# A change to a kernel

A Trainium2 kernel in Tile for eight cores. Each change is traced through the code before it is run; then its result is given, and at the end why.

## The inputs

From the reference program:

~~~python
kernel_name = 'mk_xattn_ffn_d1_seqx_r2_ea7b79'
~~~

The reference program's inputs, by name, type and shape, before any split over the cores:

~~~text
x: bfloat16 [32, 100, 512]
ctx_1024: bfloat16 [32, 722, 512]
L0_xattn_ln_g: bfloat16 [512]
L0_xattn_ln_b: bfloat16 [512]
L0_xattn_w_in: bfloat16 [1024, 512]
L0_xattn_wp_w1: bfloat16 [128, 256]
L0_xattn_wp_b1: bfloat16 [128]
L0_xattn_wp_ln_g: bfloat16 [128]
L0_xattn_wp_ln_b: bfloat16 [128]
L0_xattn_wp_w2: bfloat16 [3, 128]
L0_xattn_wp_b2: bfloat16 [3]
L0_xattn_w_out: bfloat16 [512, 1024]
L0_xattn_b_out: bfloat16 [512]
L0_ffn_W: bfloat16 [8, 512, 512]
L0_ffn_b: bfloat16 [8, 512]
L0_ffn_logits: bfloat16 [8]
L0_ffn_u: bfloat16 [8]
~~~

## The kernel

This version passes the check below.

~~~python
from contextlib import ExitStack
import concourse.bass as bass
import concourse.tile as tile
from concourse import mybir
from concourse.masks import make_identity
BF = mybir.dt.bfloat16
F32 = mybir.dt.float32
U32 = mybir.dt.uint32
AF = mybir.ActivationFunctionType
ALU = mybir.AluOpType
AX = mybir.AxisListType
NB, NQ, NM, D, H, HD = 4, 100, 722, 512, 8, 128
NT = 6
NQ_ALL, NM_ALL = 32 * NQ, 32 * NM
GROUPS = [list(range(8))]
EPS = 1e-5
def input_shard_spec():
    dim0 = (("core_a", "core_b", "hbm"), None, None)
    return {"x": dim0, "ctx_1024": dim0}
def kernel(tc, ins, outs):
    nc = tc.nc
    V, A, G, PE, SP = nc.vector, nc.scalar, nc.gpsimd, nc.tensor, nc.sync
    out = outs[0]
    rows = [min(128, NM - t * 128) for t in range(NT)]
    A.preload_act_table_set("natural_log_exp_and_others")
    with ExitStack() as st:
        cp = st.enter_context(tc.sbuf_pool(name="const", bufs=1))
        sm = st.enter_context(tc.sbuf_pool(name="small", bufs=4))
        kk = st.enter_context(tc.sbuf_pool(name="kk", bufs=2))
        c3 = st.enter_context(tc.sbuf_pool(name="ctxp", bufs=3))
        early = ExitStack()
        ep = early.enter_context(tc.sbuf_pool(name="early", bufs=1))
        wk = early.enter_context(tc.sbuf_pool(name="earlyw", bufs=2))
        kp = st.enter_context(tc.psum_pool(name="kp", bufs=3))
        tp = st.enter_context(tc.psum_pool(name="tp", bufs=2))
        mp = st.enter_context(tc.psum_pool(name="mp", bufs=3))
        st.enter_context(tc.manual_schedule(engines={mybir.EngineType.PE, mybir.EngineType.Pool, mybir.EngineType.DVE, mybir.EngineType.Activation}))
        xt = cp.tile([NQ + 1, NB, D], BF, name="xt")
        gb8 = cp.tile([8, 128], BF, name="gb8")
        ctx = [c3.tile([128, NT, D], BF, name=f"ctx{b}", tag="ctx") for b in range(NB)]
        win = ep.tile([128, H, D], BF, name="win")
        cin = ins["ctx_1024"]
        def load_ctx(b, lo, hi):
            t1 = min(hi, 5)
            SP.dma_start(
                out=ctx[b][:, lo:t1, :],
                in_=cin[b, lo * 128:t1 * 128, :].rearrange("(t p) d -> p t d", p=128),
            )
            if hi == 6:
                SP.dma_start(out=ctx[b][:rows[5], 5, :], in_=cin[b, 640:NM, :])
        wv = ins["L0_xattn_w_in"].rearrange("(h p) d -> p h d", p=128)
        A.dma_start(out=gb8[0:4, :], in_=ins["L0_xattn_ln_g"].rearrange("(k p) -> k p", p=128))
        A.dma_start(out=gb8[4:8, :], in_=ins["L0_xattn_ln_b"].rearrange("(k p) -> k p", p=128))
        load_ctx(0, 0, 3)
        SP.dma_start(out=win[:, 0:4, :], in_=wv[:, 0:4, :])
        SP.dma_start(out=win[:, 4:8, :], in_=wv[:, 4:8, :])
        load_ctx(0, 3, 6)
        SP.dma_start(out=xt[:NQ], in_=ins["x"].rearrange("b n d -> n b d"))
        uu = cp.tile([1, 8], BF, name="uu")
        lg = cp.tile([1, 8], BF, name="lg")
        A.dma_start(out=uu[:], in_=ins["L0_ffn_u"][:].unsqueeze(0))
        A.dma_start(out=lg[:], in_=ins["L0_ffn_logits"][:].unsqueeze(0))
        load_ctx(1, 0, 6)
        load_ctx(2, 0, 6)
        for b in range(NB):
            SP.dma_start(out=xt[NQ:NQ + 1, b, :], in_=ins["L0_xattn_b_out"][:].unsqueeze(0))
        w1n = cp.tile([128, 2, HD], BF, name="w1n")
        SP.dma_start(out=w1n[:], in_=ins["L0_xattn_wp_w1"].rearrange("j (c d) -> j c d", c=2))
        vecs = {}
        for nm, key in (("b1", "L0_xattn_wp_b1"), ("lng", "L0_xattn_wp_ln_g"), ("lnb", "L0_xattn_wp_ln_b")):
            vecs[nm] = cp.tile([8, HD], BF, name=nm)
            SP.dma_start(out=vecs[nm][:], in_=ins[key][:].partition_broadcast(8))
        w2 = cp.tile([8, 3, HD], BF, name="w2")
        SP.dma_start(out=w2[:], in_=ins["L0_xattn_wp_w2"][:, :].partition_broadcast(8))
        b2 = cp.tile([8, 3], BF, name="b2")
        SP.dma_start(out=b2[:], in_=ins["L0_xattn_wp_b2"][:].partition_broadcast(8))
        load_ctx(3, 0, 6)
        ident = cp.tile([128, 128], BF, name="ident")
        make_identity(nc, ident[:])
        epsc = cp.tile([128, 1], F32, name="epsc")
        G.memset(epsc[:], EPS)
        pay = cp.tile([128, 12], F32, name="pay")
        G.memset(pay[:], 0.0)
        ones8 = cp.tile([8, 128], F32, name="ones8")
        G.memset(ones8[:], 1.0)
        idx1 = cp.tile([128, NQ], BF, name="idx1")
        G.affine_select(out=idx1[:], in_=ident[:, :NQ], compare_op=ALU.not_equal, fill=1.0, base=-NQ,
                        pattern=[[0, NQ]], channel_multiplier=1)
        row1 = cp.tile([128, NQ], BF, name="row1")
        G.memset(row1[:], 0.0)
        G.memset(row1[0:1, :], 1.0)
        fb = cp.tile([128, D], BF, name="fb")
        G.memset(fb[:], 0.0)
        Rd = cp.tile([128, NB, H, NQ], BF, name="Rd")
        G.memset(Rd[:], 0.0)
        sT = [cp.tile([128, 128], BF, name=f"sT{i}") for i in range(4)]
        for i in range(4):
            G.memset(sT[i][:], 0.0)
        identf = cp.tile([128, 128], F32, name="identf")
        V.tensor_copy(identf[:], ident[:])
        offd = cp.tile([128, 128], F32, name="offd")
        V.tensor_scalar(offd[:], ident[:], -1.0, 1.0, ALU.mult, ALU.add)
        gbc = cp.tile([128, 8], F32, name="gbc")
        WT = cp.tile([128, 4, H * HD], BF, name="WT")
        cT = [cp.tile([128, 4, NM], BF, name=f"cT{b}", tag="cT", bufs=3) for b in range(NB)]
        cacc = cp.tile([128, 4, NB, 2], F32, name="cacc")
        QT = cp.tile([128, H, NB, NQ], BF, name="QT")
        qr = cp.tile([8, NB, NQ], BF, name="qr")
        Mb = [cp.tile([128, H, HD + 2], BF, name=f"Mb{b}") for b in range(NB)]
        woT = cp.tile([128, H, D], BF, name="woT")
        w1T = cp.tile([128, 2, HD], BF, name="w1T")
        wf = cp.tile([128, 4, D], BF, name="wf")
        cf = cp.tile([128, 8], F32, name="cf")
        prv = cp.tile([96, 132], F32, name="prv")
        sel = cp.tile([96, 8, 12], F32, name="sel")
        G.memset(sel[:], 0.0)
        G.affine_select(out=sel[:], in_=sel[:], compare_op=ALU.not_equal, fill=1.0, base=0,
                        pattern=[[-12, 8], [-1, 12]], channel_multiplier=1)
        sel12 = cp.tile([96, 12], F32, name="sel12")
        V.tensor_reduce(sel12[:], sel[:].rearrange("p r c -> p c r"), AX.X, ALU.add)
        xq = ep.tile([NQ, NB, D], BF, name="xq")
        xqT = ep.tile([128, 4, NB * NQ], BF, name="xqT")
        qc = ep.tile([NQ, NB, H, HD], BF, name="qc")
        cs = ep.tile([128, H, HD], BF, name="cs")
        crv = ep.tile([128, 8, HD], BF, name="crv")
        mvc = [cp.tile([128, NT, 2], F32, name=f"mvc{b}") for b in range(NB)]
        for b in range(NB):
            G.memset(mvc[b][:], 1.0)
        S = {}
        def one(shape, nm, dt=F32):
            return sm.tile(shape, dt, name=nm, bufs=1)
        def rs_act(r, v, P=128):
            A.activation(r, v, AF.Ln, bias=epsc[:P])
            A.activation(r, r, AF.Exp, scale=-0.5)
        def hs_1(key, bn, P, n, E):
            n2, t1, t2 = (one([128, n], f"{nm}{key}")[:P] for nm in ("hn", "ht", "hr"))
            mean, m2 = bn[:, :, 1], bn[:, :, 2]
            E.tensor_tensor(n2, mean, mean, ALU.mult)
            E.tensor_scalar(t1, m2, 1.0 / HD, None, ALU.mult)
            E.tensor_scalar(t2, m2, 2.0 / 127.0, 2.0, ALU.mult, ALU.min)
            E.tensor_tensor(n2, n2, t1, ALU.add)
            S["hs", key] = n2, t1, t2, m2
        def hs_act(key):
            n2, t1, _, m2 = S["hs", key]
            A.activation(n2, n2, AF.Ln, scale=float(HD))
            A.activation(t1, m2, AF.Ln, scale=1.0 / 127.0, bias=1.0)
            A.activation(n2, n2, AF.Exp, scale=-0.5)
            A.activation(t1, t1, AF.Exp, scale=-1.0)
        def hs_2(key, E, out):
            _, t1, t2, _ = S["hs", key]
            E.tensor_tensor(out, t2, t1, ALU.mult)
        def gb_stage():
            gbp = tp.tile([128, 8], BF, name="gbp", tag="tr")
            PE.transpose(gbp[:], gb8[:], ident[0:8, 0:8])
            V.tensor_copy(gbc[:], gbp[:])
        def w_stage(hf, k0, ev):
            ps = tp.tile([128, 2, 512], BF, name="wtp", tag="tr")
            for k in (k0, k0 + 1):
                for h in range(4):
                    PE.transpose(ps[:, k - k0, h * HD:(h + 1) * HD], win[:, hf * 4 + h, k * 128:(k + 1) * 128], ident[:])
            ev(WT[:, k0:k0 + 2, hf * 512:(hf + 1) * 512], ps[:])
        def ln_s(*tiles):
            bns = []
            for b, t in tiles:
                S["mv", b] = mvc[b]
                bns.append(sm.tile([128, 6], F32, name="bnc"))
                V.bn_stats(bns[-1][:rows[t]], ctx[b][:rows[t], t, :])
            for (b, t), bn in zip(tiles, bns):
                V.bn_aggr(mvc[b][:rows[t], t, :], bn[:rows[t]])
        def ln_r(b, g):
            r = one([128, 3], f"rc{b}{g}")
            rs_act(r[:], S["mv", b][:, 3 * g:3 * g + 3, 1])
            S["r", b, g] = r
        def ln_n(b, g, engines):
            r = S["r", b, g]
            nm = one([128, 3], f"nmc{b}{g}")
            V.scalar_tensor_tensor(nm[:], S["mv", b][:, 3 * g:3 * g + 3, 0], -1.0, r[:], ALU.mult, ALU.mult)
            for j in range(3):
                t = 3 * g + j
                p = rows[t]
                c = ctx[b][:p, t, :]
                if engines[j] is A:
                    A.activation(c, c, AF.Identity, bias=nm[:p, j:j + 1], scale=r[:p, j:j + 1])
                else:
                    engines[j].tensor_scalar(c, c, r[:p, j:j + 1], nm[:p, j:j + 1], ALU.mult, ALU.add)
        def c_T(b, g, ks=(0, 2)):
            ts = range(3 * g, 3 * g + 3)
            n = sum(rows[t] for t in ts)
            for k0 in ks:
                ps = tp.tile([128, 2, 384], BF, name="ctp", tag="tr")
                for k in (k0, k0 + 1):
                    for t in ts:
                        p, j = rows[t], t - 3 * g
                        PE.transpose(ps[:, k - k0, j * 128:j * 128 + p], ctx[b][:p, t, k * 128:(k + 1) * 128], ident[:p, :p])
                for k in (k0, k0 + 1):
                    A.activation(cT[b][:, k, g * 384:g * 384 + n], ps[:, k - k0, :n], AF.Identity,
                                 bias=gbc[:, 4 + k:5 + k], scale=gbc[:, k:k + 1], accum_out=cacc[:, k, b, g:g + 1])
        def x_1():
            mv = one([NQ, NB, 2], "mvx")
            bns = [sm.tile([NQ, 6], F32, name="bnx") for b in range(NB)]
            for b in range(NB):
                V.bn_stats(bns[b][:], xt[:NQ, b, :])
            for b in range(NB):
                V.bn_aggr(mv[:, b, :], bns[b][:])
            S["mvx"] = mv
        def x_2():
            r1 = one([NQ, NB], "r1")
            rs_act(r1[:], S["mvx"][:, :, 1], NQ)
            vv = one([NQ, NB], "vv")
            V.tensor_tensor(vv[:], r1[:], r1[:], ALU.mult)
            V.tensor_tensor(vv[:], vv[:], S["mvx"][:, :, 1], ALU.mult)
            S["r1"], S["vv"] = r1, vv
        def x_3():
            r2 = one([NQ, NB], "r2")
            rs_act(r2[:], S["vv"][:], NQ)
            V.tensor_tensor(r2[:], r2[:], S["r1"][:], ALU.mult)
            nmx = one([NQ, NB], "nmx")
            V.scalar_tensor_tensor(nmx[:], S["mvx"][:, :, 0], -1.0, r2[:], ALU.mult, ALU.mult)
            for b in range(NB):
                V.tensor_scalar(xq[:, b, :], xt[:NQ, b, :], r2[:, b:b + 1], nmx[:, b:b + 1], ALU.mult, ALU.add)
        def x_T():
            for k in range(4):
                ps = tp.tile([128, NB * NQ], BF, name="xtp", tag="tr")
                for b in range(NB):
                    PE.transpose(ps[:, b * NQ:(b + 1) * NQ], xq[:, b, k * 128:(k + 1) * 128], ident[:NQ, :NQ])
                A.activation(xqT[:, k, :], ps[:], AF.Identity, bias=gbc[:, 4 + k:5 + k], scale=gbc[:, k:k + 1],
                             accum_out=pay[:, k:k + 1])
        def proj(lhs, p, dst, bn, now, between=None):
            for hf in range(2):
                if hf and between:
                    between()
                ps = kp.tile([128, 512], F32, name="kps", tag="kps")
                for k in range(4):
                    PE.matmul(ps[:p], lhs[:, k, :], WT[:, k, hf * 512:(hf + 1) * 512], start=k == 0, stop=k == 3)
                A.copy(dst[:, hf * 4:hf * 4 + 4, :], ps[:p].rearrange("p (h d) -> p h d", h=4))
                if now:
                    f_stats(dst, bn, hf * 4, hf * 4 + 4)
        def f_stats(dst, bn, lo=0, hi=H):
            for h in range(lo, hi, 2):
                V.bn_stats(bn[:, h:h + 2, :].rearrange("p h s -> p (h s)"), dst[:, h:h + 2, :].rearrange("p h d -> p d h"))
        def q_proj(b):
            qb = wk.tile([NQ, H, HD], BF, name="qb", bufs=4)
            bn = wk.tile([NQ, H, 3], F32, name="bnq", bufs=4)
            proj(xqT[:, :, b * NQ:(b + 1) * NQ], NQ, qb[:], bn[:], False)
            S["q", b] = qb, bn
        def q_stats(b):
            qb, bn = S["q", b]
            f_stats(qb, bn)
            hs_1(f"q{b}", bn[:], NQ, H, G)
        def q_cen(b):
            qb, bn = S["q", b]
            G.tensor_tensor(qc[:, b], qb[:], bn[:, :, 1:2].to_broadcast([NQ, H, HD]), ALU.subtract)
        def q_hat(b):
            qb, _ = S["q", b]
            r = S["hs", f"q{b}"][0]
            qh = wk.tile([NQ, H, HD], BF, name="qh")
            V.tensor_tensor(qh[:], qb[:], r.unsqueeze(2).to_broadcast([NQ, H, HD]), ALU.mult)
            rb = wk.tile([NQ, H], BF, name="qrb")
            hs_2(f"q{b}", G, rb[:])
            S["qh", b] = qh, rb
        def q_tr(b):
            qh, rb = S["qh", b]
            ps = tp.tile([128, 9 * NQ], BF, name="qtp", tag="tr")
            for h in range(H):
                PE.transpose(ps[:, h * NQ:(h + 1) * NQ], qh[:, h, :], ident[:NQ, :NQ])
            PE.transpose(ps[:8, H * NQ:], rb[:], ident[:NQ, :NQ])
            A.copy(QT[:, :, b, :], ps[:, :H * NQ].rearrange("p (h n) -> p h n", h=H))
            V.tensor_copy(qr[:, b, :], ps[:8, H * NQ:])
        def q_diag():
            for h in range(H):
                SP.dma_start(out=Rd[h:h + 1, :, h, :], in_=qr[h:h + 1])
        def corr(hf):
            ps = mp.tile([128, 4, HD], F32, name="csp", tag="mps")
            for j in range(4):
                h = hf * 4 + j
                for b in range(NB):
                    PE.matmul(ps[:, j, :], qc[:, b, h, :], qc[:, b, h, :], start=b == 0, stop=b == NB - 1)
            A.copy(cs[:, hf * 4:hf * 4 + 4, :], ps[:])
        def corr_swap():
            with tc.collective(replica_groups=GROUPS, shared_outs=[crv[:]], sems=1) as cc:
                inc = cc.remote_dma_broadcast_einops(crv[:], cs[:], remote_sem=cc.sems[0], rearrange="R p S f -> S p R f")
                cc.wait_inc(cc.sems[0], inc, acquire=[crv[:]])
        def corr_score():
            cr = one([128, HD], "cr")
            V.tensor_reduce(cr[:], crv[:].rearrange("p r f -> p f r"), AX.X, ALU.add)
            V.tensor_tensor(cr[:], cr[:], offd[:], ALU.mult)
            junk = one([128, HD], "crj")
            V.scalar_tensor_tensor(junk[:], cr[:], 1.0, cr[:], ALU.mult, ALU.mult, accum_out=pay[:, 8:9])
        def pay_sums():
            V.tensor_reduce(pay[:, 4:8], cacc[:].rearrange("p k b g -> p k (b g)"), AX.X, ALU.add)
        def share_sums():
            pay_sums()
            ps = mp.tile([12, 128], F32, name="ptp", tag="mps")
            PE.transpose(ps[:], pay[:], identf[:])
            payT = one([12, 132], "payT")
            G.memset(payT[:], 0.0)
            A.activation(payT[:, 0:128], ps[:], AF.Copy, accum_out=payT[:, 128:129])
            with tc.collective(replica_groups=GROUPS, shared_outs=[prv[:]], sems=1) as cc:
                inc = cc.remote_dma_broadcast_einops(prv[:], payT[:], remote_sem=cc.sems[0], repeat="R c p -> S (R c) p")
                cc.wait_inc(cc.sems[0], inc, acquire=[prv[:]])
        def k_tile(b, t, between=None):
            if t == 0:
                Kb = kk.tile([128, NT, H, HD], BF, name="Kb")
                Kh = kk.tile([128, NT, H, HD + 2], BF, name="Kh")
                bn = kk.tile([128, NT, H, 3], F32, name="bnk")
                V.memset(bn[:, NT - 1], 1.0)
                S["k", b] = Kb, Kh, bn
            Kb, Kh, bn = S["k", b]
            p = rows[t]
            proj(cT[b][:, :, t * 128:t * 128 + p], p, Kb[:p, t], bn[:p, t], 6 * b + t > 20, between)
        def k_stats(b, t):
            Kb, _, bn = S["k", b]
            f_stats(Kb[:rows[t], t], bn[:rows[t], t])
        def k_hs(b, lo, hi, E=None):
            bn = S["k", b][2]
            key = f"k{b}{lo}"
            hs_1(key, bn[:, lo:hi].rearrange("p t h s -> p (t h) s"), 128, (hi - lo) * H, E or G)
            for u in range(lo, hi):
                S["kg", b, u] = key, u - lo
        def k_ratio(b, lo, hi, E=None):
            hs_2(f"k{b}{lo}", E or G, S["k", b][1][:, lo:hi, :, HD].rearrange("p t h -> p (t h)"))
        def k_hat(b, t, E=None):
            E = E or G
            Kb, Kh, _ = S["k", b]
            key, j = S["kg", b, t]
            r = S["hs", key][0]
            p = rows[t]
            E.tensor_tensor(Kh[:p, t, :, 0:HD], Kb[:p, t], r[:p, j * H:(j + 1) * H].unsqueeze(2).to_broadcast([p, H, HD]), ALU.mult)
        def m_stage(b, i):
            Kb, Kh, _ = S["k", b]
            h0 = 3 * i
            n = min(3, H - h0)
            ps = mp.tile([128, 3, HD + 1], F32, name="mps", tag="mps")
            for j in range(n):
                for t in range(NT):
                    p = rows[t]
                    PE.matmul(ps[:, j, :], Kb[:p, t, h0 + j, :], Kh[:p, t, h0 + j, 0:HD + 1], start=t == 0, stop=t == NT - 1)
            A.copy(Mb[b][:, h0:h0 + n, 0:HD + 1], ps[:, :n, :])
        mlast = []
        def m_last(lo, hi):
            b = NB - 1
            Kb, Kh, _ = S["k", b]
            if lo == 0:
                for i in range(3):
                    mlast.append(mp.tile([128, 3, HD + 1], F32, name="mpl", tag="mps"))
            for h in range(H):
                for t in range(lo, hi):
                    p = rows[t]
                    PE.matmul(mlast[h // 3][:, h % 3, :], Kb[:p, t, h, :], Kh[:p, t, h, 0:HD + 1],
                              start=t == 0 and h % 3 == 0, stop=t == NT - 1 and h in (2, 5, 7))
            if hi == NT:
                for i in range(3):
                    n = min(3, H - 3 * i)
                    ev = V.tensor_copy if i == 1 else A.copy
                    ev(Mb[b][:, 3 * i:3 * i + n, 0:HD + 1], mlast[i][:, :n, :])
        def ffn_1():
            gm = one([1, 8], "gm")
            A.activation(gm[:], uu[:], AF.Ln)
            V.tensor_scalar(gm[:], gm[:], -1.0, 1e-18, ALU.mult, ALU.max)
            S["gm"] = gm
        def ffn_2():
            gm = S["gm"]
            A.activation(gm[:], gm[:], AF.Ln)
            V.scalar_tensor_tensor(gm[:], gm[:], -1.0, lg[:], ALU.mult, ALU.add)
            mx = one([1, 8], "mx")
            V.max(mx[:], gm[:])
            mi = one([1, 8], "mi", U32)
            V.max_index(mi[:], mx[:], gm[:])
            idx = SP.value_load(mi[0:1, 0:1], min_val=0, max_val=7)
            SP.dma_start(out=wf[:], in_=ins["L0_ffn_W"][bass.ds(idx, 1), :, :].rearrange("o (k p) e -> p (o k) e", p=128))
            SP.dma_start(out=fb[0:1, :], in_=ins["L0_ffn_b"][bass.ds(idx, 1), :])
        won = []
        def load_won(i):
            w = c3.tile([128, NT, D], BF, name=f"won{i}", tag="ctx")
            won.append(w[:, 0:4, :])
            SP.dma_start(out=w[:, 0:4, :], in_=ins["L0_xattn_w_out"].rearrange("(c p) e -> p c e", p=128)[:, :, i * D:(i + 1) * D])
        def wo_stage(h):
            ps = tp.tile([128, 2, D], BF, name="wop", tag="tr")
            for j in range(2):
                for c in range(4):
                    PE.transpose(ps[:, j, c * 128:(c + 1) * 128], won[h // 4][:, c, (h % 4 + j) * 128:(h % 4 + j + 1) * 128], ident[:])
            A.copy(woT[:, h:h + 2, :], ps[:])
        def w1_stage():
            ps = tp.tile([128, 2, HD], BF, name="w1p", tag="tr")
            for c in range(2):
                PE.transpose(ps[:, c, :], w1n[:, c, :], ident[:])
            V.tensor_copy(w1T[:], ps[:])
        def co_1():
            ps = mp.tile([128, 12], F32, name="gsp", tag="mps")
            PE.matmul(ps[:], prv[:, 0:128], sel12[:], start=True, stop=True)
            gs = one([128, 8], "gs")
            V.tensor_scalar(gs[:, 0:4], ps[:, 0:4], 1.0 / NQ_ALL, None, ALU.mult)
            V.tensor_scalar(gs[:, 4:8], ps[:, 4:8], 1.0 / NM_ALL, None, ALU.mult)
            ghl = one([128, 2, 8], "ghl", BF)
            V.tensor_copy(ghl[:, 0, :], gs[:])
            V.tensor_tensor(ghl[:, 1, :], gs[:], ghl[:, 0, :], ALU.subtract)
            S["g"] = ghl
        def co_2():
            gv = S["g"][:].rearrange("p i (s k) -> p k i s", s=2)
            ps = mp.tile([128, H, 2, 2], F32, name="gps", tag="mps")
            for h in range(H):
                for k in range(4):
                    PE.matmul(ps[:, h], WT[:, k, h * HD:(h + 1) * HD], gv[:, k], start=k == 0, stop=k == 3)
            fsb = one([128, H, 2, 2], "fsb")
            V.tensor_copy(fsb[:], ps[:])
            ft = one([128, 2, H], "ft")
            V.tensor_tensor(ft[:].rearrange("p s h -> p h s"), fsb[:, :, 0, :], fsb[:, :, 1, :], ALU.add)
            fhl = one([128, 2, 2, H], "fhl", BF)
            V.tensor_copy(fhl[:, 0], ft[:])
            V.tensor_tensor(fhl[:, 1], ft[:], fhl[:, 0], ALU.subtract)
            S["f"] = fhl
            ps = mp.tile([8, 1], F32, name="dps", tag="mps")
            PE.matmul(ps[:], sel[:, :, 8], prv[:, 128:129], start=True, stop=True)
            dc = one([8, 1], "dc")
            V.tensor_scalar(dc[:], ps[:], 2.0 ** -60, None, ALU.max)
            S["dc"] = dc
        def co_3():
            fhl, dc = S["f"], S["dc"]
            A.activation(dc[:], dc[:], AF.Ln)
            A.activation(dc[:], dc[:], AF.Exp, scale=0.5)
            A.activation(dc[:], dc[:], AF.Exp, scale=-5.0 / (NQ_ALL * HD * HD))
            ps = mp.tile([128, HD], F32, name="h1p", tag="mps")
            n = 0
            for i in range(2):
                for s in range(2):
                    PE.matmul(ps[:H, :], fhl[:, i, s, :], w1T[:, s, :], start=n == 0, stop=n == 3)
                    n += 1
            h1 = one([8, HD], "h1")
            V.tensor_tensor(h1[:], ps[:H, :], vecs["b1"][:], ALU.add)
            bn = one([8, 6], "bn8")
            mv = one([8, 2], "mv8")
            V.bn_stats(bn[:], h1[:])
            V.bn_aggr(mv[:], bn[:])
            S["h1"], S["mv8"] = h1, mv
        def co_4():
            h1, mv = S["h1"], S["mv8"]
            r8 = one([8, 1], "r8")
            rs_act(r8[:], mv[:, 1:2], 8)
            V.tensor_scalar(h1[:], h1[:], mv[:, 0:1], r8[:], ALU.subtract, ALU.mult)
            V.tensor_tensor(h1[:], h1[:], vecs["lng"][:], ALU.mult)
            V.tensor_tensor(h1[:], h1[:], vecs["lnb"][:], ALU.add)
            V.tensor_scalar(h1[:], h1[:], 0.0, None, ALU.max)
            lo = one([8, 3, HD], "lo")
            V.tensor_tensor(lo[:], w2[:], h1[:].unsqueeze(1).to_broadcast([8, 3, HD]), ALU.mult)
            l3 = one([8, 3], "l3")
            V.tensor_reduce(l3[:], lo[:], AX.X, ALU.add)
            V.tensor_tensor(l3[:], l3[:], b2[:], ALU.add)
            m3 = one([8, 1], "m3")
            V.tensor_reduce(m3[:], l3[:], AX.X, ALU.max)
            V.tensor_scalar(l3[:], l3[:], m3[:], None, ALU.subtract)
            S["l3"] = l3
        def co_5():
            l3 = S["l3"]
            s3 = one([8, 1], "s3")
            A.activation(l3[:], l3[:], AF.Exp, accum_out=s3[:])
            V.reciprocal(s3[:], s3[:])
            V.tensor_scalar(l3[:], l3[:], s3[:], None, ALU.mult)
            ca = one([8, 1], "ca")
            V.scalar_tensor_tensor(ca[:], l3[:, 1:2], S["dc"][:], l3[:, 0:1], ALU.mult, ALU.add)
            dg = one([8, 8], "dg")
            V.tensor_scalar(dg[:], identf[:8, :8], ca[:], None, ALU.mult)
            S["dg"], S["ww"] = dg, l3[:, 2:3]
        def co_6():
            ps = mp.tile([128, 8], F32, name="cfp", tag="mps")
            PE.matmul(ps[:], ones8[:], S["dg"][:], start=True, stop=True)
            V.tensor_copy(cf[:], ps[:])
            for h in range(H):
                if h % 2:
                    A.activation(QT[:, h], QT[:, h], AF.Copy, scale=cf[:, h:h + 1])
                else:
                    V.tensor_scalar(QT[:, h], QT[:, h], cf[:, h:h + 1], None, ALU.mult)
        def o_s(b):
            ps = tp.tile([8, 128], BF, name="stp", tag="tr")
            PE.transpose(ps[:], Mb[b][:, :, HD], ident[:])
            V.tensor_scalar(sT[b][:8], ps[:], S["ww"], None, ALU.mult)
        def o_mix(b):
            oT = lp.tile([128, H, NQ], BF, name="oT")
            for hf in range(2):
                ps = tp.tile([128, 4, NQ], F32, name="ops", tag="tr")
                for j in range(4):
                    h = hf * 4 + j
                    PE.matmul(ps[:, j, :], Mb[b][:, h, 0:HD], QT[:, h, b, :], start=True, stop=False)
                    PE.matmul(ps[:, j, :], sT[b][:], Rd[:, b, h, :], start=False, stop=True)
                ev = V.tensor_copy if hf else A.copy
                ev(oT[:, hf * 4:hf * 4 + 4, :], ps[:])
            S["oT", b] = oT
        def o_x(b):
            ps = kp.tile([128, D], F32, name="yps", tag="kps")
            PE.matmul(ps[:NQ], idx1[:NQ + 1], xt[:, b, :], start=True, stop=False)
            S["y", b] = ps
        def o_proj(b):
            oT, ps = S["oT", b], S["y", b]
            for h in range(H):
                PE.matmul(ps[:NQ], oT[:, h, :], woT[:, h, :], start=False, stop=h == H - 1)
            bn = sm.tile([NQ, 6], F32, name="bnf")
            mv = sm.tile([NQ, 2], F32, name="mvf")
            V.bn_stats(bn[:], ps[:NQ])
            V.bn_aggr(mv[:], bn[:])
            r = sm.tile([NQ, 1], F32, name="rf")
            rs_act(r[:], mv[:, 1:2], NQ)
            x1 = lp.tile([NQ, D], F32, name="x1")
            A.copy(x1[:], ps[:NQ])
            xh = lp.tile([NQ, D], BF, name="xh")
            V.tensor_scalar(xh[:], ps[:NQ], mv[:, 0:1], r[:], ALU.subtract, ALU.mult)
            S["xh", b], S["x1", b] = xh, x1
        def o_T(b):
            xh = S["xh", b]
            ps = tp.tile([128, 4, NQ], BF, name="ftp", tag="tr")
            for k in range(4):
                PE.transpose(ps[:, k, :], xh[:, k * 128:(k + 1) * 128], ident[:NQ, :NQ])
            fT = lp.tile([128, 4, NQ], BF, name="fT")
            A.copy(fT[:], ps[:])
            S["fT", b] = fT
        def o_ffn(b, cc):
            fT, x1 = S["fT", b], S["x1", b]
            ps = kp.tile([128, D], F32, name="fps", tag="kps")
            PE.matmul(ps[:NQ], row1[:], fb[:], start=True, stop=False)
            for k in range(4):
                PE.matmul(ps[:NQ], fT[:, k, :], wf[:, k, :], start=False, stop=k == 3)
            fin = lp.tile([NQ, D], BF, name="fin")
            V.tensor_tensor(fin[:], ps[:NQ], x1[:], ALU.add)
            inc = cc.remote_dma_broadcast_einops(every[b][:], fin[:], remote_sem=cc.sems[b], repeat="R p f -> S p R f")
            cc.wait_inc(cc.sems[b], inc, acquire=[every[b][:]])
            SP.dma_start(out=out.rearrange("(r b) p f -> b p r f", b=NB)[b], in_=every[b][:])
        def open_late():
            early.close()
            p = st.enter_context(tc.sbuf_pool(name="late", bufs=2, reuse_waits="tile"))
            return p, [p.tile([NQ, 8, D], BF, name=f"every{b}", tag="every", bufs=NB) for b in range(NB)]
        gb_stage()
        w_stage(0, 0, A.copy)
        w_stage(0, 2, A.copy)
        ln_s((0, 0), (0, 1), (0, 2))
        ln_r(0, 0)
        ln_n(0, 0, (A, V, G))
        w_stage(1, 0, V.tensor_copy)
        w_stage(1, 2, V.tensor_copy)
        c_T(0, 0)
        ln_s((0, 3), (0, 4), (0, 5))
        ln_r(0, 1)
        ln_n(0, 1, (V, G, G))
        ln_at = {2: [6], 3: [7, 8], 4: [9, 10], 5: [11], 6: [12, 13], 7: [14, 15], 8: [16, 17], 9: [18, 19], 10: [20, 21],
                 11: [22, 23]}
        steps = {}
        def at(n, f, *a):
            steps.setdefault(n, []).append((f, a))
        def run(n):
            for f, a in steps.pop(n, ()):
                f(*a)
        at(-0.5, x_1)
        at(0, x_2)
        at(1, x_3)
        at(1, c_T, 0, 1)
        at(0, ffn_1)
        at(1, ffn_2)
        at(3, x_T)
        for b in range(NB):
            at(4 + b, q_proj, b)
            at(4.5 + b, q_stats, b)
            at(5 + b, q_cen, b)
            at(11, hs_act, f"q{b}")
            at(13 + b, q_hat, b)
            at(14 + b, q_tr, b)
        for n, ms in ln_at.items():
            at(n - 0.8, ln_s, *((m // 6, m % 6) for m in ms))
            for m in ms:
                b, t = m // 6, m % 6
                if m % 3 == 2:
                    at(n, ln_r, b, t // 3)
                    at(n + 0.5, ln_n, b, t // 3, (A, G, G))
                    at(n + 1.5, c_T, b, t // 3, (0,))
                    at(n + 2, c_T, b, t // 3, (2,))
        for n in range(21):
            at(n + 0.5, k_stats, n // 6, n % 6)
        for b in range(NB):
            for lo, hi in ((0, 3), (3, 6)) if b < 3 else ((0, 3), (3, 5), (5, 6)):
                late = b == 3 and lo > 0
                n = 6 * b + hi - 1 + (0 if late else 0.5)
                at(n, k_hs, b, lo, hi, V if late else G)
                at(n + 0.5, hs_act, f"k{b}{lo}")
                if not late:
                    at(n + 0.5, k_ratio, b, lo, hi)
                    for u in range(lo, hi):
                        at(n + 0.5 + (u - lo) * (1 if b < 3 else 0.5), k_hat, b, u)
        for b, n in ((0, 11), (1, 16)):
            at(n, m_stage, b, 0)
            at(n, m_stage, b, 1)
            at(n + (b > 0), m_stage, b, 2)
        at(8, load_won, 0)
        at(11, load_won, 1)
        at(9, corr, 0)
        at(9, corr, 1)
        at(9, corr_swap)
        at(11, w1_stage)
        at(12, corr_score)
        at(13, share_sums)
        at(14, wo_stage, 0)
        at(15, wo_stage, 2)
        at(17.1, q_diag)
        at(17, wo_stage, 4)
        at(18, wo_stage, 6)
        at(15, co_1)
        at(15.5, co_2)
        at(16.5, co_3)
        at(16.5, co_4)
        at(18, co_5)
        at(19, co_6)
        at(20, o_s, 0)
        at(20, o_s, 1)
        at(20, o_mix, 0)
        at(21, m_stage, 2, 0)
        at(21, m_stage, 2, 1)
        at(21, o_x, 0)
        at(21, o_proj, 0)
        at(22, m_stage, 2, 2)
        at(22, o_mix, 1)
        at(22, o_T, 0)
        at(22.5, o_s, 2)
        lp = every = None
        for n in range(24):
            run(n - 0.8)
            k_tile(n // 6, n % 6, lambda: run(n - 0.5))
            run(n)
            run(n + 0.1)
            if n == 17:
                lp, every = open_late()
        rest = {}
        for n in sorted(steps):
            for f, a in steps[n]:
                rest.setdefault(f.__name__, []).append((f, a))
        print(rest)
        k_ratio(3, 3, 5, V)
        k_hat(3, 3)
        k_hat(3, 4, V)
        hs_act("k35")
        m_last(0, 3)
        k_ratio(3, 5, 6, V)
        k_hat(3, 5, V)
        o_x(1)
        o_proj(1)
        with tc.collective(replica_groups=GROUPS, shared_outs=[e[:] for e in every], sems=NB) as cc:
            o_ffn(0, cc)
            m_last(3, 5)
            o_mix(2)
            m_last(5, 6)
            o_T(1)
            o_x(2)
            o_proj(2)
            o_s(3)
            o_ffn(1, cc)
            o_mix(3)
            o_T(2)
            o_x(3)
            o_proj(3)
            o_ffn(2, cc)
            o_T(3)
            o_ffn(3, cc)
~~~

## The check

Each version is built for the chip and then run in the instruction-level simulator with its race detector on. The run must end, and the outputs must be finite and agree with the reference within bounds. A version can fail by a data race, a semaphore race, a deadlock, NaN or inf, wrong values, a read of memory that it has not written, or a refusal by the build. The simulator fills memory that was never written with NaN and refuses most reads of bytes that still belong to an earlier tile. Tile gives a tile its slot at its first write; tiles of one tag take their slots in the order in which the code first writes them, while other ready work may be reordered; a deadlock over slots is found when the kernel is built.

## Change 1, to the kernel above

~~~diff
--- before.py
+++ after.py
@@ -193,8 +193,11 @@
                         p, j = rows[t], t - 3 * g
                         PE.transpose(ps[:, k - k0, j * 128:j * 128 + p], ctx[b][:p, t, k * 128:(k + 1) * 128], ident[:p, :p])
                 for k in (k0, k0 + 1):
-                    A.activation(cT[b][:, k, g * 384:g * 384 + n], ps[:, k - k0, :n], AF.Identity,
-                                 bias=gbc[:, 4 + k:5 + k], scale=gbc[:, k:k + 1], accum_out=cacc[:, k, b, g:g + 1])
+                    o, i, s = cT[b][:, k, g * 384:g * 384 + n], ps[:, k - k0, :n], cacc[:, k, b, g:g + 1]
+                    if b >= 2 and k % 2:
+                        V.scalar_tensor_tensor(o, i, gbc[:, k:k + 1], gbc[:, 4 + k:5 + k].to_broadcast([128, n]), ALU.mult, ALU.add, accum_out=s)
+                    else:
+                        A.activation(o, i, AF.Identity, bias=gbc[:, 4 + k:5 + k], scale=gbc[:, k:k + 1], accum_out=s)
         def x_1():
             mv = one([NQ, NB, 2], "mvx")
             bns = [sm.tile([NQ, 6], F32, name="bnx") for b in range(NB)]
@@ -557,8 +560,8 @@
             at(4 + b, q_proj, b)
             at(4.5 + b, q_stats, b)
             at(5 + b, q_cen, b)
-            at(11, hs_act, f"q{b}")
-            at(13 + b, q_hat, b)
+            at(10 + b, hs_act, f"q{b}")
+            at(10.5 + b, q_hat, b)
             at(14 + b, q_tr, b)
         for n, ms in ln_at.items():
             at(n - 0.8, ln_s, *((m // 6, m % 6) for m in ms))
@@ -566,7 +569,7 @@
                 b, t = m // 6, m % 6
                 if m % 3 == 2:
                     at(n, ln_r, b, t // 3)
-                    at(n + 0.5, ln_n, b, t // 3, (A, G, G))
+                    at(n + 0.5, ln_n, b, t // 3, (A, G, G) if b == 1 else (A, V, V) if b == 2 else (V, V, V))
                     at(n + 1.5, c_T, b, t // 3, (0,))
                     at(n + 2, c_T, b, t // 3, (2,))
         for n in range(21):
@@ -580,7 +583,7 @@
                 if not late:
                     at(n + 0.5, k_ratio, b, lo, hi)
                     for u in range(lo, hi):
-                        at(n + 0.5 + (u - lo) * (1 if b < 3 else 0.5), k_hat, b, u)
+                        at(n + 0.5 + (u - lo) * (1 if b < 3 else 0.5), k_hat, b, u, V if b == 1 and u in (1, 4) else G)
         for b, n in ((0, 11), (1, 16)):
             at(n, m_stage, b, 0)
             at(n, m_stage, b, 1)
~~~

### Trace

1. The hunks in the diff's order.
 - `c_T`: for `b >= 2` and odd `k`, the PSUM-to-`cT` evacuation moves from ScalarE to `V.scalar_tensor_tensor`. It touches `ps` (pool `tp`, tag "tr", 2 buffers), `cT[b]`, `gbc` and `cacc`.
 - q schedule: `hs_act q{b}` moves from 11 to 10+b, and `q_hat` from 13+b to 10.5+b. `q_tr` stays at 14+b. Tags `qh` and `qrb` in pool `earlyw` are touched.
 - `ln_n`: the engine tuple becomes (A,G,G) for b=1, (A,V,V) for b=2 and (V,V,V) for b=3. It works in place on `ctx`.
 - `k_hat`: b=1, u in (1,4) goes to VectorE. It reads `Kb` and `r`, and writes `Kh`.

2. Operands of the new `c_T` instruction. `i` is BF16 in PSUM, the scalar `gbc[:, k:k+1]` is F32 [128,1] in SBUF, `in1` is a `[128, n]` broadcast of an F32 column in SBUF, the output is BF16 in SBUF, and `accum_out` is F32 in SBUF. The Trainium skill's PSUM page allows VectorE one tensor input from PSUM at any dtype, and there is one. The output is not in PSUM, so the 4-byte write rule does not apply. The value is i*g+b, as in the activation, and the accumulator sums it. `corr_score` uses the same instruction with `accum_out`. `n` is 384 for g=0 and 338 for g=1 (128+128+82), which matches the slice. In group 1, tile t=5 has 82 rows and the transposes write j*128..j*128+82 = 256..338, so every read column is written. No fault in values.

3. Who writes `cacc` before `pay_sums` at 13? The last group is m=23, at n=11 in `ln_at`. Its `c_T(3,1)` runs at 12.5 for k=0,1 and at 13 for k=2,3. Both are registered in the `ln_at` loop, before `at(13, share_sums)`, so at step 13 they precede it in the code. The dependency exists, with VectorE and ScalarE as writers. This closes.

4. The `ln_n` tuples. `ln_at` starts at m=6, so b is 1, 2 or 3 and each gets a three-entry tuple. `engines[j] is A` selects the activation form, and V takes the `tensor_scalar` that G took. `r` and `nm` are F32 columns of SBUF tiles written by `ln_r` and the preceding V instruction. Closes.

5. `k_hat` with V or G passed explicitly. For b=3 the call in the loop covers only (0,3), with G, as the default was. For b=1, `S["kg",1,u]` is set by `k_hs` at an earlier key (8.5 for lo=0, 11.5 for lo=3), and `hs_act` is at 9 or 12. `k_hat(1,1)` lands at 10 and `k_hat(1,4)` at 13. Written before read; the operands are all SBUF. Closes.

6. `hs_act` before `q_hat`. For b=0: 10, then 10.5. For b=3: 13, then 13.5. `hs_1` ran at 4.5+b, at latest 7.5. The main loop calls `run(n - 0.5)` inside `k_tile`, so 10.5, 11.5, 12.5 and 13.5 run in the middle of `k_tile` n=11, 12, 13 and 14. No key is skipped. Values are in order.

7. Slots of `qh`. `wk` is `early.enter_context(tc.sbuf_pool(name="earlyw", bufs=2))`. In `q_hat`: `qh = wk.tile([NQ, H, HD], BF, name="qh")` has no `bufs=`, so there are 2 slots; `qrb` likewise. The reader is `PE.transpose(ps[:, h * NQ:(h + 1) * NQ], qh[:, h, :], ...)` in `q_tr`.
 Before: `q_hat(0)` 13, `q_hat(1)` 14, `q_tr(0)` 14, `q_hat(2)` 15, so slot 0 had its last reader in the code before the third writer.
 After: `q_hat(0)` at 10.5 takes slot 0, `q_hat(1)` at 11.5 takes slot 1, and `q_hat(2)` at 12.5 needs slot 0. Its release needs `q_tr(0)`, which stands at 14.
 Question: can PE reach `q_tr(0)` while VectorE stands at `q_hat(2)`?

8. Engine order. `tc.manual_schedule(engines={PE, Pool, DVE, Activation})` names both PE and DVE, so their queues follow the code. The Trainium skill's PSUM page says VectorE is strict FIFO and that TensorE matmuls start and complete in program order. VectorE therefore runs nothing after the `q_hat(2)` write until slot 0 is free.

9. PE work between 12.5 and 14. At 12.5 the q loop registered its entries first, so `q_hat(2)` precedes `c_T(3,1,(0,))`. That call allocates a "tr" tile; its k=1 half is now evacuated by V (b=3, k odd), behind `q_hat(2)`. At 13, `c_T(3,1,(2,))` takes another "tr" tile, whose k=3 half is also evacuated by V. `tp` has `bufs=2`, so after these two both slots are held. `q_tr(0)` then asks for `ps = tp.tile([128, 9 * NQ], BF, name="qtp", tag="tr")`, the third, and must wait for the 12.5 tile, whose V reader is behind `q_hat(2)`.
 The cycle: `q_hat(2)` on V waits for `q_tr(0)` on PE; `q_tr(0)` waits for a "tr" slot; that slot waits for V's evacuation; that evacuation stands behind `q_hat(2)`.

10. Is there a second, independent cycle? At 13 `share_sums` runs `pay_sums()`, a `V.tensor_reduce` into `pay[:, 4:8]`, then `PE.transpose(ps[:], pay[:], identf[:])`. Both come after `q_hat(2)` in the code and before `q_tr(0)`. PE cannot pass the `pay` transpose, which needs the V reduce behind `q_hat(2)`. So even with ScalarE evacuating all of `c_T`, the loop closes.

11. Could an earlier `q_tr(0)` exist? The only registration is `at(14 + b, q_tr, b)`. None earlier. `q_hat(3)` at 13.5 would also need slot 1 before `q_tr(1)` at 15, so the same shortage repeats.

12. Weighing. The new arithmetic and engine choices hold up. The schedule asks for a third `qh` slot out of two before the first reader of slot 0, with VectorE work that PE needs in between. In the fixed engine order this is certain, not a matter of timing. The forecast is a deadlock over the slots of `qh`, found when the kernel is built, before any numeric or race check.

Verdict before the run: it deadlocks (chance of passing: 3 in 100).

### Result

The version deadlocked.

~~~text
concourse.bass_interp.DeadlockException: Deadlock detected!
Tile qrb_1129 (needed by I-1130, InstTensorTensor from kernel.py::151) is waiting for a slot of tag 'qrb' (without tag= or offset=, a tile's tag is its name) of pool 'earlyw' (bufs=2); all of that tag's slots are held by qrb_1064, qrb_967.
Tile qh_1127 (needed by I-1128, InstTensorTensor from kernel.py::260) is waiting for a slot of tag 'qh' (without tag= or offset=, a tile's tag is its name) of pool 'earlyw' (bufs=2); all of that tag's slots are held by qh_1062, qh_965.
If the tiles on a line above must be live at the same time, raise bufs= for their tag or give some of them another tag.
Core 0, ins I-1139, InstTensorScalarPtr from kernel.py::198 deadlocked waiting for instruction I-1128, InstTensorTensor from kernel.py::260 to start in instruction I-1139
Core 0, ins I-1140, InstBNStats from kernel.py::243 deadlocked waiting for instruction I-1139, InstTensorScalarPtr from kernel.py::198 to start in instruction I-1140
Core 0, ins I-1141, InstBNStats from kernel.py::243 deadlocked waiting for instruction I-1140, InstBNStats from kernel.py::243 to start in instruction I-1141
Core 0, ins I-1142, InstBNStats from kernel.py::243 deadlocked waiting for instruction I-1141, InstBNStats from kernel.py::243 to start in instruction I-1142
Core 0, ins I-1162, InstTensorScalarPtr from kernel.py::198 deadlocked waiting for instruction I-1143, InstBNStats from kernel.py::243 to start in instruction I-1162
Core 0, ins I-1163, InstTensorTensor from kernel.py::331 deadlocked waiting for instruction I-1162, InstTensorScalarPtr from kernel.py::198 to start in instruction I-1163
Core 0, ins I-1164, InstTensorReduce from kernel.py::293 deadlocked waiting for instruction I-1162, InstTensorScalarPtr from kernel.py::198 to complete in instruction I-1164
Core 0, ins I-1164, InstTensorReduce from kernel.py::293 deadlocked waiting for instruction I-1139, InstTensorScalarPtr from kernel.py::198 to complete in instruction I-1164
[cut]
~~~

## Trying a fix

Steps 7 to 10 found it: I-1128 is `q_hat(2)`'s `qh` write, short of a slot like `qrb`; I-1139 is the VectorE evacuation behind it, I-1164 the `pay_sums` reduce. All four pairs precede `q_tr(0)`, so a repair must supply four slots; this keeps the new schedule.

~~~diff
--- before.py
+++ after.py
@@ -257,7 +257,7 @@
             qb, _ = S["q", b]
             r = S["hs", f"q{b}"][0]
-            qh = wk.tile([NQ, H, HD], BF, name="qh")
+            qh = wk.tile([NQ, H, HD], BF, name="qh", bufs=4)
             V.tensor_tensor(qh[:], qb[:], r.unsqueeze(2).to_broadcast([NQ, H, HD]), ALU.mult)
-            rb = wk.tile([NQ, H], BF, name="qrb")
+            rb = wk.tile([NQ, H], BF, name="qrb", bufs=4)
             hs_2(f"q{b}", G, rb[:])
             S["qh", b] = qh, rb
~~~

Each of the four `q_hat` calls gets its own slot, so VectorE no longer waits for a later `q_tr`. Two more `qh` buffers cost 4096 bytes per partition and two `qrb` buffers little more. A count of the pools gives roughly 193 KB while `early` is open, below the usable SBUF. The remaining risk is a fault hidden in the VectorE form of `c_T`, whose operands and order looked sound in the trace. Chance of passing: 88 in 100.

The patched version passed the check.

The patched version passed, so `c_T`'s VectorE form passes the check too; it was not run on a chip. The patch cures the fault and gives up no part of the change, only some SBUF. No run tested either `bufs=4` alone. "a repair must supply four slots" is false: `q_tr` at `11 + b` would stand before the next `q_hat` in the code, so by that order two slots would do; this was not run. The "roughly 193 KB" is an estimate that no run printed.

## Why change 1 failed

A tile's slot is freed after its last use, here by its last reader. Where `manual_schedule` fixes the engine order, that reader must not need work queued behind a writer still waiting for the slot, unless another slot of the tag comes free first. The rule comes from the code's pools, its fixed order and the slot message. Before the change, each `q_tr(b)` stood ahead of `q_hat(b + 1)` in the code, so two slots were enough.

On a chip. The build stops while the instructions are being ordered, so no program exists and nothing reaches a chip.

The trace in hindsight. The forecast was right. Steps 7 to 10 decided it. The printed messages confirm the VectorE side of the chain; the PE side rests on the code.

Step 7 gives the right keys in "`q_hat(1)` 14, `q_tr(0)` 14" but lists them in the wrong order: at key 14 `q_tr(0)` is registered in the b=0 trip, before `q_hat(1)` in the b=1 trip, so it runs first. The old order therefore never had two unread `qh` tiles in the code; the conclusion stands.

The message also lists `qrb`, written by Pool, which step 7 covered with "`qrb` likewise" without following it. Whether `qrb` alone would stop the build was not run. The failed version never ran, so it did not test the values of step 2; the patched version did, and it passed.

To carry over. When a writer is moved earlier under a fixed engine order, count against `bufs` the tiles of its tag that are first written before the oldest tile's last reader, then see whether the reader's engine needs any work queued behind the writer that lacks a slot.
